# Node pass of the second layer: residual add moved from TensorE to GpSimd and PSUM evacuation reordered; edge pass: the two mask semaphores separated

A Trainium2 kernel in raw Bass, reviewed for correctness before it was run.

## The reference

~~~python
import numpy as np
import jax
import jax.numpy as jnp
def _softmax(x, axis=-1):
    return jax.nn.softmax(x, axis=axis)
def _gelu(x):
    return jax.nn.gelu(x, approximate=True)
def _silu(x):
    return jax.nn.silu(x)
def _sigmoid(x):
    return jax.nn.sigmoid(x)
def _layernorm(x, axis=-1, eps=1e-05):
    m = jnp.mean(x, axis=axis, keepdims=True)
    v = jnp.var(x, axis=axis, keepdims=True)
    return (x - m) / jnp.sqrt(v + eps)
def _scatter_add(tgt, idx, src, axis=0):
    return tgt.at[idx].add(src)
def _segment_sum(src, seg, n):
    return jax.ops.segment_sum(src, seg, n)
kernel_name = 'mk_gnn_preln_d2_gnn_r64_351d27'
def setup_inputs(seed: int=0):
    np.random.seed(seed)
    _w = jnp.asarray
    def _rec_inputs():
        import jax
        import jax.numpy as jnp
        _gk = jax.random.key(seed)
        x = -0.0001006 + 1 * jax.random.normal(jax.random.fold_in(_gk, 1), (50000, 96), jnp.float32)
        src = jax.random.randint(jax.random.fold_in(_gk, 2), (25000,), 0, 50000, jnp.int32)
        dst = jax.random.randint(jax.random.fold_in(_gk, 3), (25000,), 0, 50000, jnp.int32)
        _o = jnp.argsort(dst, stable=True)
        src = src[_o]
        dst = dst[_o]
        edge_attr_96 = -4.21973e-05 + 0.999841 * jax.random.normal(jax.random.fold_in(_gk, 12), (25000, 96), jnp.float32)
        return (x, src, dst, edge_attr_96)
    x, src, dst, edge_attr_96 = _rec_inputs()
    def _L0_gnn_setup():
        import jax, jax.numpy as jnp
        import numpy as np
        N = 50000
        E = 12500
        D = 96
        H = 4
        L = 2
        NEG_SLOPE = 0.2
        EPS_BN = 1e-05
        def _gat_layer(x, src, dst, W, a_src, a_dst, b):
            h = (x @ W).reshape(N, H, D)
            alpha_src = jnp.einsum('nhd,hd->nh', h, a_src)
            alpha_dst = jnp.einsum('nhd,hd->nh', h, a_dst)
            e = jax.nn.leaky_relu(alpha_src[src] + alpha_dst[dst], NEG_SLOPE)
            m = jax.ops.segment_max(e, dst, num_segments=N)
            p = jnp.exp(e - m[dst])
            denom = jax.ops.segment_sum(p, dst, num_segments=N)
            alpha = p / (denom[dst] + 1e-16)
            msg = h[src] * alpha[:, :, None]
            out = jax.ops.segment_sum(msg, dst, num_segments=N)
            return out.mean(axis=1) + b
        key = jax.random.key(seed)
        ks = jax.random.split(key, 8)
        x = jax.random.normal(ks[0], (N, D), dtype=jnp.float32)
        edge_index = jax.random.randint(ks[1], (2, E), 0, N, dtype=jnp.int64)
        W = jax.random.normal(ks[2], (L, D, H * D), dtype=jnp.float32) / np.sqrt(D).astype(np.float32)
        att_src = jax.random.normal(ks[3], (L, H, D), dtype=jnp.float32) * 0.1
        att_dst = jax.random.normal(ks[4], (L, H, D), dtype=jnp.float32) * 0.1
        bias = jnp.zeros((L, D), dtype=jnp.float32)
        gamma = jnp.ones((L, D), dtype=jnp.float32)
        beta = jnp.zeros((L, D), dtype=jnp.float32)
        return dict(x=x, edge_index=edge_index, W=W, att_src=att_src, att_dst=att_dst, bias=bias, gamma=gamma, beta=beta)
    _L0_gnn_all = _L0_gnn_setup()
    _L0_gnn_in = {k: v for k, v in _L0_gnn_all.items() if k in ('W', 'att_src', 'att_dst', 'bias', 'gamma', 'beta')}
    del _L0_gnn_all
    def _L1_gnn_setup():
        import jax, jax.numpy as jnp
        import numpy as np
        N_NODES = 50000
        N_EDGES = 12500
        EMB = 96
        HID = 2 * EMB
        key = jax.random.key(seed)
        ks = jax.random.split(key, 8)
        h = jax.random.normal(ks[0], (N_NODES, EMB), dtype=jnp.float32)
        edge_attr = jax.random.normal(ks[1], (N_EDGES, EMB), dtype=jnp.float32)
        src = jax.random.randint(ks[2], (N_EDGES,), 0, N_NODES, dtype=jnp.int32)
        dst = jax.random.randint(ks[3], (N_EDGES,), 0, N_NODES, dtype=jnp.int32)
        W1 = jax.random.normal(ks[4], (EMB, HID), dtype=jnp.float32) * (1.0 / np.sqrt(EMB))
        b1 = jnp.zeros((HID,), dtype=jnp.float32)
        W2 = jax.random.normal(ks[5], (HID, EMB), dtype=jnp.float32) * (1.0 / np.sqrt(HID))
        b2 = jnp.zeros((EMB,), dtype=jnp.float32)
        eps = jnp.zeros((1,), dtype=jnp.float32)
        return {'h': h, 'edge_attr': edge_attr, 'src': src, 'dst': dst, 'W1': W1, 'b1': b1, 'W2': W2, 'b2': b2, 'eps': eps}
    _L1_gnn_all = _L1_gnn_setup()
    _L1_gnn_in = {k: v for k, v in _L1_gnn_all.items() if k in ('W1', 'b1', 'W2', 'b2', 'eps')}
    del _L1_gnn_all
    return {'x': x, 'src': src, 'dst': dst, 'edge_attr_96': edge_attr_96, 'L0_gnn_W': _L0_gnn_in['W'], 'L0_gnn_att_src': _L0_gnn_in['att_src'], 'L0_gnn_att_dst': _L0_gnn_in['att_dst'], 'L0_gnn_bias': _L0_gnn_in['bias'], 'L0_gnn_gamma': _L0_gnn_in['gamma'], 'L0_gnn_beta': _L0_gnn_in['beta'], 'L1_gnn_W1': _L1_gnn_in['W1'], 'L1_gnn_b1': _L1_gnn_in['b1'], 'L1_gnn_W2': _L1_gnn_in['W2'], 'L1_gnn_b2': _L1_gnn_in['b2'], 'L1_gnn_eps': _L1_gnn_in['eps']}
def reference(x, src, dst, edge_attr_96, L0_gnn_W, L0_gnn_att_src, L0_gnn_att_dst, L0_gnn_bias, L0_gnn_gamma, L0_gnn_beta, L1_gnn_W1, L1_gnn_b1, L1_gnn_W2, L1_gnn_b2, L1_gnn_eps):
    import jax
    import jax.numpy as jnp
    def _L0_gnn_ref(x, edge_index, W, att_src, att_dst, bias, gamma, beta):
        import jax, jax.numpy as jnp
        import numpy as np
        N = 50000
        E = 12500
        D = 96
        H = 4
        L = 2
        NEG_SLOPE = 0.2
        EPS_BN = 1e-05
        def _gat_layer(x, src, dst, W, a_src, a_dst, b):
            h = (x @ W).reshape(N, H, D)
            alpha_src = jnp.einsum('nhd,hd->nh', h, a_src)
            alpha_dst = jnp.einsum('nhd,hd->nh', h, a_dst)
            e = jax.nn.leaky_relu(alpha_src[src] + alpha_dst[dst], NEG_SLOPE)
            m = jax.ops.segment_max(e, dst, num_segments=N)
            p = jnp.exp(e - m[dst])
            denom = jax.ops.segment_sum(p, dst, num_segments=N)
            alpha = p / (denom[dst] + 1e-16)
            msg = h[src] * alpha[:, :, None]
            out = jax.ops.segment_sum(msg, dst, num_segments=N)
            return out.mean(axis=1) + b
        loops = jnp.arange(N, dtype=edge_index.dtype)
        ei = jnp.concatenate([edge_index, jnp.stack([loops, loops])], axis=1)
        src, dst = (ei[0], ei[1])
        for l in range(L):
            x_res = x
            out = _gat_layer(x, src, dst, W[l], att_src[l], att_dst[l], bias[l])
            mu = out.mean(axis=0)
            var = out.var(axis=0)
            out = (out - mu) / jnp.sqrt(var + EPS_BN) * gamma[l] + beta[l]
            x = jax.nn.relu(out) + x_res
        return x
    def _L1_gnn_ref(h, edge_attr, src, dst, W1, b1, W2, b2, eps):
        import jax, jax.numpy as jnp
        import numpy as np
        N_NODES = 50000
        N_EDGES = 12500
        EMB = 96
        HID = 2 * EMB
        m = h[src] + edge_attr
        aggr = jax.ops.segment_sum(m, dst, num_segments=N_NODES)
        hidden = jax.nn.relu(aggr @ W1 + b1)
        mlp_out = hidden @ W2 + b2
        out = (1.0 + eps[0]) * h + mlp_out
        return out
    edge_index = jnp.stack([src, dst])
    h = jnp.maximum(_layernorm(x, axis=-1), 0.0)
    x = x + _L0_gnn_ref(h, edge_index, L0_gnn_W, L0_gnn_att_src, L0_gnn_att_dst, L0_gnn_bias, L0_gnn_gamma, L0_gnn_beta)
    h = jnp.maximum(_layernorm(x, axis=-1), 0.0)
    x = x + _L1_gnn_ref(h, edge_attr_96, src, dst, L1_gnn_W1, L1_gnn_b1, L1_gnn_W2, L1_gnn_b2, L1_gnn_eps)
    return x
_drawn_inputs = setup_inputs
def setup_inputs(seed=0):
    import zlib
    import numpy as np
    out = dict(_drawn_inputs(seed))
    spreads = {'L0_gnn_bias': (0.0, 0.8),
     'L0_gnn_gamma': (1.0, 0.2),
     'L0_gnn_beta': (0.0, 0.1),
     'L1_gnn_b1': (0.0, 0.338),
     'L1_gnn_b2': (0.0, 0.1)}
    factors = {}
    for name, (base, spread) in spreads.items():
        noise = np.random.default_rng([zlib.crc32(name.encode()), seed]).standard_normal(out[name].shape)
        drawn = base * np.exp(spread * noise) if base else spread * noise
        out[name] = jnp.asarray(drawn.astype(out[name].dtype))
    for name, factor in factors.items():
        out[name] = (out[name] * factor).astype(out[name].dtype)
    return out
~~~

## The kernel before

This version passed the check below.

Parts that the change does not touch are left out, as marked.

~~~python
import concourse.bass as bass
import concourse.mybir as mybir
from contextlib import ExitStack
fp32 = mybir.dt.float32
i32 = mybir.dt.int32
ALU = mybir.AluOpType
ACT = mybir.ActivationFunctionType
AX = mybir.AxisListType
N, E, D, H = 50000, 25000, 96, 4
LAYERS = 2
P = 125
CHUNKS = 20
TILES = 20
ET = TILES // 2
NODES_C = N // CHUNKS
EDGES_C = E // CHUNKS
EDGE_TILES = E // P
COLS = TILES * P
TG = 4
GROUPS = TILES // TG
RG = 5
RGROUPS = TILES // RG
LANES = H * CHUNKS
HD = H * D
SLOPE, EPS, TINY = 0.2, 1e-05, 1e-16
BIG = 1.0e30
# ... lines 27 to 46 left out
class Stage(ExitStack):
# ... lines 48 to 50 left out
    def sb(self, name, shape, dt=fp32):
        return self.enter_context(self.nc.sbuf_tensor(f"{self.tag}_{name}", list(shape), dt))
    def pair(self, name, shape, dt=fp32):
        return [self.sb(f"{name}{b}", shape, dt) for b in range(2)]
    def bank(self, name):
        return self.enter_context(self.nc.psum_tensor(f"{self.tag}_{name}", [P, 512], fp32))
    def sem(self, name):
        self.used.append(self.nc.alloc_semaphore(f"{self.tag}_{name}"))
# ... lines 59 to 219 left out
class Layernorm:
    STEPS = 4
# ... lines 222 to 273 left out
def first_layer(nc, K, A):
    x_nodes = A["x"].rearrange("(c p j) f -> c p (j f)", c=CHUNKS, p=P)
    out0_nodes = K.out[0].rearrange("(c p j) f -> c p (j f)", c=CHUNKS, p=P)
    with Stage(nc, "first") as st:
        sb, pair, bank, sem, sems = st.sb, st.pair, st.bank, st.sem, st.sems
        NODE, EDGE = 0, 1
# ... lines 280 to 447 left out
def edge_softmax(nc, K, l):
    with Stage(nc, f"softmax{l}") as st:
        sb, pair, bank, sem, sems = st.sb, st.pair, st.bank, st.sem, st.sems
        LE = (LANES, EDGES_C)
# ... lines 452 to 462 left out
        FOUR = (4, 4, 2)
        SCANS = 5
        @block.tensor
        def _(pe):
# ... lines 467 to 478 left out
            for s in range(SCANS):
# ... lines 480 to 484 left out
                off = 0 if forward else 1
                nc.tensor.transpose(link_col[0:LANES, 0:1], links[0:1, off:off + LANES], K.eye[0:1, 0:1]).then_inc(col_done, 1)
            pe.wait_ge(alpha_ready, 1)
            for k, lanes in enumerate((prob, own_prob)):
# ... lines 489 to 560 left out
def aggregate(nc, K, l):
    V = H * D
    with Stage(nc, f"aggr{l}") as st:
# ... lines 564 to 583 left out
        def _(sp):
# ... lines 585 to 588 left out
            def body(c, b, i):
                wait(sp, dst_done, (c - 1) * ET)
                sp.sem_inc(sp_go, 1)
                sp.dma_start(xT[b][:, :], K.pairT[l][c]).then_inc(loaded[b], 16)
                wait(sp, masks_ready, (c - 1) * (ET // 2))
                sp.sem_inc(sp_go, 1)
                sp.dma_start(dst_row[b][:, :, :].rearrange("p j e -> p (j e)"),
                             bc(K.dst_rows[c].unsqueeze(0), [P, EDGES_C])).then_inc(row_loaded[b], 16)
                if not first(c):
                    store(c - 1, 1 - b)
# ... lines 599 to 605 left out
        def _(pool):
            def scatter(c, b, i):
                wait(pool, scattered[b], i * (16 * ET))
                pool.sem_inc(pool_go, 1)
                pool.tensor_copy(index[b][:, :], K.tail_i[:, bass.ds(c * ET, ET)]).then_inc(index_ready, 1)
                pool.wait_ge(index_ready, c + 1)
                for j in range(ET):
                    wait(pool, out_evac, c * ET + (j + 1))
                    pool.sem_inc(pool_go, 1)
                    pool.indirect_dma_start(K.out[l][:, :], bass.IndirectOffsetOnAxis(index[b][:, j:j + 1], 0),
                                            out_row[b][:, j, :], None, bounds_check=N - 1,
                                            oob_is_err=False).then_inc(scattered[b], 16)
            def body(c, b, i):
                if not first(c):
# ... lines 620 to 625 left out
        def _(dve):
# ... lines 627 to 634 left out
            def masks(c, b, j):
# ... lines 636 to 638 left out
                nc.vector.tensor_tensor(carry[b][:, j:j + 2, :], rows,
                                        bc(K.prev_last[:, at].unsqueeze(2), [P, 2, P]), ALU.is_equal).then_inc(masks_ready, 1)
            def body(c, b, i):
                wait(dve, src_prod, (c - 1) * ET)
                wait(dve, dst_prod, (c - 1) * ET)
                nc.vector.tensor_copy(alpha[b][:, :, :], K.alpha_flat[:, :, bass.ds(c * ET, ET)]).then_inc(alpha_ready, 1)
                wait(dve, alpha_ready, c + 1)
                for j in range(ET):
# ... lines 647 to 649 left out
                    nc.vector.tensor_tensor(prod[q][:, 0:H, :], src_v[s][0:P, 0:V].rearrange("p (h f) -> p h f", h=H),
                                            bc(alpha[b][:, 0:H, j].unsqueeze(2), [P, H, D]), ALU.mult).then_inc(src_prod, 1)
                    if j or not first(c):
                        add_heads(*earlier(c, b, j, 1))
# ... lines 654 to 686 left out
        def _(pe):
            def run_sums(c, b, j):
                s, q = j % 2, place(b, j)
                if j % 2 == 0:
                    wait(pe, masks_ready, c * (ET // 2) + (j // 2 + 1))
                wait(pe, part_ready, c * ET + (j + 1))
                wait(pe, out_evac, c * ET + (j - 1))
# ... lines 694 to 696 left out
                nc.tensor.matmul(sums[s][0:P, 0:D], lhsT=carry[b][:, j, :], rhs=before,
                                 start=False, stop=True).then_inc(sums_done, 1)
            def body(c, b, i):
                wait(pe, loaded[b], i * 16 + 16)
                for j in range(ET):
                    s = j % 2
                    wait(pe, src_prod, c * ET + (j - 1))
                    nc.tensor.matmul(src_v[s][0:P, 0:V], lhsT=xT[b][:, j * P:(j + 1) * P], rhs=K.w[l][:, :],
                                     start=True, stop=True).then_inc(src_done, 1)
                    wait(pe, dst_prod, c * ET + (j - 1))
                    nc.tensor.matmul(dst_v[s][0:P, 0:V], lhsT=xT[b][:, (ET + j) * P:(ET + j + 1) * P], rhs=K.w[l][:, :],
                                     start=True, stop=True).then_inc(dst_done, 1)
                    if j >= 2 or not first(c):
                        run_sums(*earlier(c, b, j, 2))
# ... lines 711 to 714 left out
def batch_norm(nc, K, l):
    nodes = K.out[l].rearrange("(c p j) f -> c p (j f)", c=CHUNKS, p=P)
    BANKS, BUFFERS = 8, 4
    with Stage(nc, f"norm{l}") as st:
# ... lines 719 to 729 left out
        def _(sp):
            def body(c, b, i):
                wait(sp, t_done, (c - 3) * GROUPS)
                sp.sem_inc(sp_go, 1)
                dma_rows(sp, flat(row[b][:, :, :]), nodes[c], loaded[b])
# ... lines 735 to 738 left out
        def _(pe):
            def body(c, b, i):
                wait(pe, loaded[b], i * 32 + 32)
                for g in range(GROUPS):
                    wait(pe, t_used, c * GROUPS + (1 if g == 4 else g + 1 - 2 * GROUPS if g else 5 - 2 * GROUPS))
                    for k in range(TG):
                        last = nc.tensor.transpose(turned[place(b, g)][0:D, k * P:(k + 1) * P],
                                                   row[b][:, g * TG + k, :], K.eye[:, :])
                    last.then_inc(t_done, 1)
            over_chunks(pe, body, BUFFERS)
        @block.scalar
# ... lines 750 to 753 left out
        def _(dve):
            def body(c, b, i):
                for g in range(GROUPS):
                    wait(dve, t_done, c * GROUPS + (g + 1))
                    nc.vector.bn_stats(stats[:, bass.ds(c * GROUPS + g, 1), :].rearrange("p a s -> p (a s)"),
                                       turned[place(b, g)][0:D, 0:TG * P]).then_inc(t_used, 1)
# ... lines 760 to 770 left out
def second_layer(nc, K, A):
    out0_nodes = K.out[0].rearrange("(c p j) f -> c p (j f)", c=CHUNKS, p=P)
    out1_nodes = K.out[1].rearrange("(c p j) f -> c p (j f)", c=CHUNKS, p=P)
    NODE, EDGE = 0, 1
    with Stage(nc, "second") as st:
# ... lines 776 to 794 left out
        def _(sp):
            def load(c, b, i):
                wait(sp, t_done, bank_no(c - 2, NODE, GROUPS))
                sp.sem_inc(sp_go, 1)
                dma_rows(sp, flat(row[NODE][b][:, :, :]), out0_nodes[c], row_loaded[NODE][b])
                wait(sp, res_stored[NODE][b], i * 16)
                sp.sem_inc(sp_go, 1)
                wait(sp, rows_done, c * RGROUPS - RGROUPS)
                sp.sem_inc(sp_go, 1)
                sp.dma_start(resT[NODE][b][:, :], K.h0T[c]).then_inc(res_loaded[NODE][b], 16)
                wait(sp, t_done, bank_no(c - 2, EDGE, GROUPS))
                sp.sem_inc(sp_go, 1)
                dma_rows(sp, flat(row[EDGE][b][:, ET:TILES, :]), K.out_pairs[0][c], row_loaded[EDGE][b])
# ... lines 808 to 812 left out
            def store(c, b):
                wait(sp, added[NODE], c + 1)
                sp.sem_inc(sp_go, 1)
                sp.dma_start(K.x1T[c], resT[NODE][b][:, :]).then_inc(res_stored[NODE][b], 16)
                wait(sp, added[EDGE], c + 1)
                sp.sem_inc(sp_go, 1)
                sp.dma_start(K.pairT[1][c], resT[EDGE][b][:, :]).then_inc(res_stored[EDGE][b], 16)
                wait(sp, rows_evac, c * RGROUPS + RGROUPS)
                sp.sem_inc(sp_go, 1)
                dma_rows(sp, out1_nodes[c], out_row[b][:, :], rows_stored[b])
# ... lines 823 to 833 left out
        def _(pool):
            def body(c, b, i):
                wait(pool, gathered[b], i * (16 * ET))
                wait(pool, t_done, bank_no(c - 2, EDGE, GROUPS))
                pool.sem_inc(pool_go, 1)
                pool.tensor_copy(index[b][:, :], K.src_i[:, bass.ds(c * ET, ET)]).then_inc(index_ready, 1)
                pool.wait_ge(index_ready, c + 1)
                pool.sem_inc(pool_go, 1)
                for j in range(ET):
                    pool.indirect_dma_start(row[EDGE][b][:, j, :], None, K.out[0][:, :],
                                            bass.IndirectOffsetOnAxis(index[b][:, j:j + 1], 0)).then_inc(gathered[b], 16)
            over_chunks(pool, body)
        @block.tensor
# ... lines 847 to 860 left out
        def _(act):
            def affine_relu(kind, c, b):
                wait(act, added[kind], c)
                for g in range(GROUPS):
                    wait(act, t_done, bank_no(c, kind, g + 1))
                    nc.scalar.activation(actT[kind][:, g * TG * P:(g + 1) * TG * P],
                                         turned[turn_bank(b, kind, g)][0:D, 0:TG * P], ACT.Relu,
                                         bias=K.shift[0][:, :], scale=K.scale[0][:, :]).then_inc(t_evac, 1)
            def body(c, b, i):
                affine_relu(NODE, c, b)
                affine_relu(EDGE, c, b)
                wait(act, rows_stored[b], i * 32)
                for k in range(RGROUPS):
                    wait(act, rows_done, c * RGROUPS + (k + 1))
                    nc.scalar.copy(out_row[b][:, k * RG * D:(k + 1) * RG * D], rows[k % 2][0:P, 0:RG * D]).then_inc(rows_evac, 1)
                wait(act, logit_done, c + 1)
                nc.scalar.copy(K.logits[:, :, bass.ds(c * ET, ET)],
# ... lines 878 to 880 left out
        def _(dve):
            def body(c, b, i):
                for kind in (NODE, EDGE):
                    wait(dve, res_loaded[kind][b], i * 16 + 16)
                    wait(dve, t_evac, bank_no(c, kind, GROUPS))
                    nc.vector.tensor_tensor(resT[kind][b][:, :], resT[kind][b][:, :], actT[kind][:, :],
                                            ALU.add).then_inc(added[kind], 1)
            over_chunks(dve, body)
def last_bank(c, g):
    return c * GROUPS + (0, 2 - GROUPS, 3 - GROUPS, 4 - GROUPS, 1)[g]
def third_nodes(nc, K, A):
    x_nodes = A["x"].rearrange("(c p j) f -> c p (j f)", c=CHUNKS, p=P)
    out1_nodes = K.out[1].rearrange("(c p j) f -> c p (j f)", c=CHUNKS, p=P)
    y_nodes = K.y.rearrange("(c p j) f -> c p (j f)", c=CHUNKS, p=P)
    with Stage(nc, "nodes") as st:
        sb, pair, bank, sem, sems = st.sb, st.pair, st.bank, st.sem, st.sems
        row, xrow = pair("row", [P, TILES, D]), pair("xrow", [P, TILES, D])
        resT = pair("resT", [D, COLS])
        actT = sb("actT", [D, COLS])
        ysum, norm, final = (pair(n, [P, TILES, D]) for n in ("ysum", "norm", "final"))
        ln = Layernorm(nc, st, "ln")
        src_row = pair("src_row", [P, ET, D])
        index = pair("index", [P, ET], i32)
        turned = [bank(f"turned{k}") for k in range(4)]
        yp = [bank(f"yp{k}") for k in range(4)]
        row_in, res_in, x_in, y_out, gathered, src_out = (
            sems(n) for n in ("row_in", "res_in", "x_in", "y_out", "gathered", "src_out"))
        t_done, t_evac, added, y_done, y_evac, relu_done, final_half, final_ready, pool_go, index_ready, sp_go = (
            sem(n) for n in ("t_done", "t_evac", "added", "y_done", "y_evac", "relu_done", "final_half", "final_ready",
                             "pool_go", "index_ready", "sp_go"))
        block = st.enter_context(nc.Block())
        @block.sync
        def _(sp):
            def store(c, b):
                wait(sp, final_ready, c + 1)
                sp.sem_inc(sp_go, 1)
                dma_rows(sp, y_nodes[c], flat(final[b][:, :, :]), y_out[b])
            def store_src(c, b, i):
                wait(sp, gathered[b], i * (16 * ET) + 16 * ET)
                sp.sem_inc(sp_go, 1)
                dma_rows(sp, K.src_rows[c], flat(src_row[b][:, :, :]), src_out[b])
            def body(c, b, i):
                wait(sp, t_done, (c - 1) * GROUPS)
                sp.sem_inc(sp_go, 1)
                dma_rows(sp, flat(row[b][:, :, :]), out1_nodes[c], row_in[b])
                wait(sp, y_done, (c - 1) * RGROUPS)
                sp.sem_inc(sp_go, 1)
                sp.dma_start(resT[b][:, :], K.x1T[c]).then_inc(res_in[b], 16)
                dma_rows(sp, flat(xrow[b][:, :, :]), x_nodes[c], x_in[b])
                if not first(c):
                    store_src(c - 1, 1 - b, i if b else i - 1)
                if not first(c, 2):
                    store(c - 3, 1 - b)
            over_chunks(sp, body)
            store_src(CHUNKS - 1, 1, CHUNKS // 2 - 1)
            for c in (CHUNKS - 3, CHUNKS - 2, CHUNKS - 1):
                store(c, c % 2)
            for b in range(2):
                sp.wait_ge(y_out[b], 32 * CHUNKS // 2)
                sp.wait_ge(src_out[b], 32 * CHUNKS // 2)
        @block.gpsimd
        def _(pool):
            def body(c, b, i):
                wait(pool, src_out[b], i * 32)
                pool.sem_inc(pool_go, 1)
                pool.tensor_copy(index[b][:, :], K.src_i[:, bass.ds(c * ET, ET)]).then_inc(index_ready, 1)
                pool.wait_ge(index_ready, c + 1)
                pool.sem_inc(pool_go, 1)
                for j in range(ET):
                    pool.indirect_dma_start(src_row[b][:, j, :], None, K.out[1][:, :],
                                            bass.IndirectOffsetOnAxis(index[b][:, j:j + 1], 0)).then_inc(gathered[b], 16)
            over_chunks(pool, body)
        @block.tensor
        def _(pe):
            def add_x(c, b, i):
                wait(pe, x_in[b], i * 32 + 32)
                wait(pe, added, c + 1)
                for k in range(RGROUPS):
                    wait(pe, y_evac, c * RGROUPS + (k + 1 - RGROUPS))
                    nc.tensor.matmul(yp[k][0:P, 0:RG * D], lhsT=K.eye[:, :], rhs=flat(xrow[b][:, k * RG:(k + 1) * RG, :]),
                                     start=True, stop=False)
                    for r in range(RG):
                        j = k * RG + r
                        last = nc.tensor.matmul(yp[k][0:P, r * D:(r + 1) * D], lhsT=resT[b][:, j * P:(j + 1) * P],
                                                rhs=K.eye[0:D, 0:D], start=False, stop=(r == RG - 1))
                    last.then_inc(y_done, 1)
            def body(c, b, i):
                wait(pe, row_in[b], i * 32 + 32)
                for g in range(GROUPS):
                    wait(pe, t_evac, last_bank(c, g))
                    for k in range(TG):
                        last = nc.tensor.transpose(turned[g % 4][0:D, k * P:(k + 1) * P], row[b][:, g * TG + k, :], K.eye[:, :])
                    last.then_inc(t_done, 1)
                if not first(c):
                    add_x(c - 1, 1 - b, i if b else i - 1)
            over_chunks(pe, body)
            add_x(CHUNKS - 1, 1, CHUNKS // 2 - 1)
        @block.scalar
        def _(act):
            def relu(c, b):
                for g in range(GROUPS):
                    wait(act, ln.normed, c * GROUPS + (g + 1))
                    rows = flat(norm[b][:, g * TG:(g + 1) * TG, :])
                    nc.scalar.activation(rows, rows, ACT.Relu).then_inc(relu_done, 1)
            def copy_out(c, b):
                wait(act, final_ready, c - 1)
                for k in range(RGROUPS):
                    wait(act, y_done, c * RGROUPS + (k + 1))
                    nc.scalar.copy(flat(ysum[b][:, k * RG:(k + 1) * RG, :]), yp[k][0:P, 0:RG * D]).then_inc(y_evac, 1)
            def body(c, b, i):
                wait(act, added, c)
                for g in range(GROUPS):
                    wait(act, t_done, c * GROUPS + (g + 1))
                    nc.scalar.activation(actT[:, g * TG * P:(g + 1) * TG * P], turned[g % 4][0:D, 0:TG * P], ACT.Relu,
                                         bias=K.shift[1][:, :], scale=K.scale[1][:, :]).then_inc(t_evac, 1)
                if not first(c, 1):
                    ln.root(act, K, c - 2)
                if not first(c):
                    copy_out(c - 1, 1 - b)
                if not first(c, 1):
                    relu(c - 2, b)
            over_chunks(act, body)
            ln.root(act, K, CHUNKS - 2)
            copy_out(CHUNKS - 1, 1)
            relu(CHUNKS - 2, 0)
            ln.root(act, K, CHUNKS - 1)
            relu(CHUNKS - 1, 1)
        @block.vector
        def _(dve):
            def finish(c, b, i):
                wait(dve, relu_done, c * GROUPS + GROUPS)
                wait(dve, y_out[b], i * 32)
                nc.vector.scalar_tensor_tensor(final[b][:, :, :], norm[b][:, :, :], K.eps1[:, :],
                                               ysum[b][:, :, :], ALU.mult, ALU.add).then_inc(final_half, 1)
                wait(dve, final_half, c + 1)
                nc.vector.tensor_tensor(final[b][:, :, :], final[b][:, :, :],
                                        bc(K.mlp_empty[:, :].unsqueeze(1), [P, TILES, D]), ALU.add).then_inc(final_ready, 1)
            def layernorm(c, b):
                wait(dve, y_evac, c * RGROUPS + RGROUPS)
                ln.statistics(dve, ysum[b], c)
                ln.factors(dve, c)
                ln.apply(dve, ysum[b], norm[b], c)
            def body(c, b, i):
                if not first(c, 2):
                    finish(c - 3, 1 - b, i - 1 if b else i - 2)
                wait(dve, res_in[b], i * 16 + 16)
                wait(dve, t_evac, c * GROUPS + GROUPS)
                nc.vector.tensor_tensor(resT[b][:, :], resT[b][:, :], actT[:, :], ALU.add).then_inc(added, 1)
                if not first(c, 1):
                    layernorm(c - 2, b)
            over_chunks(dve, body)
            finish(CHUNKS - 3, 1, CHUNKS // 2 - 2)
            layernorm(CHUNKS - 2, 0)
            finish(CHUNKS - 2, 0, CHUNKS // 2 - 1)
            layernorm(CHUNKS - 1, 1)
            finish(CHUNKS - 1, 1, CHUNKS // 2 - 1)
def third_edges(nc, K, A):
    attr = K.attr.rearrange("(c j p) f -> c p j f", c=CHUNKS, p=P)
    HG = (TG, TG, ET - 2 * TG)
    with Stage(nc, "edges") as st:
        sb, pair, bank, sem, sems = st.sb, st.pair, st.bank, st.sem, st.sems
        row, xrow = pair("row", [P, TILES, D]), pair("xrow", [P, TILES, D])
        resT = pair("resT", [D, COLS])
        actT = sb("actT", [D, COLS])
        ysum, norm = pair("ysum", [P, TILES, D]), pair("norm", [P, TILES, D])
        ln = Layernorm(nc, st, "ln")
        msg = pair("msg", [P, ET, D])
        dst_row = sb("dst_row", [P, ET, P], i32)
        same = pair("same", [P, ET, P])
        go_on = pair("go_on", [D, ET, P])
        aggr = pair("aggr", [D, EDGES_C])
        hidden = sb("hidden", [D, 2, EDGES_C])
        base_row = pair("base_row", [P, ET, D])
        final = pair("final", [P, ET, D])
        index = pair("index", [P, ET], i32)
        turned = [bank("turned0"), bank("turned1")]
        ap = [bank(f"ap{q}") for q in range(len(HG))]
        hp = [bank("hp0"), bank("hp1")]
        mp = [bank("mp0"), hp[1]]
        row_in, res_in, x_in, ea_in, scattered = (sems(n) for n in ("row_in", "res_in", "x_in", "ea_in", "scattered"))
        dr_in = sem("dr_in")
        t_done, t_evac, added, y_done, y_sum, masks_ready, msg_ready, ap_done, aggr_ready = (
            sem(n) for n in ("t_done", "t_evac", "added", "y_done", "y_sum", "masks_ready", "msg_ready", "ap_done", "aggr_ready"))
        hp_done, hid_ready, mp_done, final_ready, blank, base_half, base_ready, pool_go, index_ready, sp_go = (
            sem(n) for n in ("hp_done", "hid_ready", "mp_done", "final_ready", "blank", "base_half", "base_ready",
                             "pool_go", "index_ready", "sp_go"))
        LAST = CHUNKS // 2 - 1
        SRC_GROUPS = -(-ET // TG)
        block = st.enter_context(nc.Block())
        @block.sync
        def _(sp):
            def load(c, b):
                wait(sp, t_done, (c - 1) * GROUPS)
                sp.sem_inc(sp_go, 1)
                dma_rows(sp, flat(row[b][:, 0:ET, :]), K.src_rows[c], row_in[b])
                dma_rows(sp, flat(row[b][:, ET:TILES, :]), K.out_pairs[1][c], row_in[b])
                wait(sp, y_done, (c - 1) * RGROUPS)
                sp.sem_inc(sp_go, 1)
                sp.dma_start(resT[b][:, :], K.pairT[1][c]).then_inc(res_in[b], 16)
                wait(sp, y_sum, (c - 1) * RGROUPS)
                sp.sem_inc(sp_go, 1)
                dma_rows(sp, flat(xrow[b][:, :, :]), K.raw_pairs[c], x_in[b])
            def load_edges(c, b):
                wait(sp, masks_ready, c)
                sp.sem_inc(sp_go, 1)
                sp.dma_start(dst_row[:, :, :].rearrange("p j e -> p (j e)"),
                             bc(K.dst_rows[c].unsqueeze(0), [P, EDGES_C])).then_inc(dr_in, 16)
                wait(sp, ap_done, (c - 1) * len(HG))
                sp.sem_inc(sp_go, 1)
                dma_rows(sp, msg[b][:, :, :], attr[c], ea_in[b])
            def body(c, b, i):
                load(c, b)
                if not first(c):
                    load_edges(c - 1, 1 - b)
            over_chunks(sp, body)
            load_edges(CHUNKS - 1, 1)
        @block.gpsimd
        def _(pool):
            def messages(c, b, i):
                wait(pool, ea_in[b], i * 32 + 32)
                wait(pool, ln.normed, c * GROUPS + SRC_GROUPS)
                pool.sem_inc(pool_go, 1)
                pool.tensor_tensor(flat(msg[b][:, :, :]), flat(norm[b][:, 0:ET, :]), flat(msg[b][:, :, :]),
                                   ALU.add).then_inc(msg_ready, 1)
            def add_b2(c, b):
                wait(pool, y_sum, c * RGROUPS + RGROUPS)
                wait(pool, final_ready, (c - 1) * 2)
                pool.sem_inc(pool_go, 1)
                pool.tensor_tensor(base_row[b][:, :, :], ysum[b][:, ET:TILES, :],
                                   bc(K.b2b[:, :].unsqueeze(1), [P, ET, D]), ALU.add).then_inc(base_half, 1)
            def scatter(c, b, i):
                wait(pool, scattered[b], i * (16 * ET))
                pool.sem_inc(pool_go, 1)
                pool.tensor_copy(index[b][:, :], K.tail_i[:, bass.ds(c * ET, ET)]).then_inc(index_ready, 1)
                pool.wait_ge(index_ready, c + 1)
                wait(pool, final_ready, c * 2 + 2)
                pool.sem_inc(pool_go, 1)
                for j in range(ET):
                    pool.indirect_dma_start(K.y[:, :], bass.IndirectOffsetOnAxis(index[b][:, j:j + 1], 0),
                                            final[b][:, j, :], None, bounds_check=N - 1,
                                            oob_is_err=False).then_inc(scattered[b], 16)
            def body(c, b, i):
                if not first(c):
                    messages(c - 1, 1 - b, i if b else i - 1)
                    add_b2(c - 1, 1 - b)
                if not first(c, 2):
                    scatter(c - 3, 1 - b, i - 1 if b else i - 2)
            over_chunks(pool, body)
            messages(CHUNKS - 1, 1, LAST)
            add_b2(CHUNKS - 1, 1)
            scatter(CHUNKS - 3, 1, LAST - 1)
            scatter(CHUNKS - 2, 0, LAST)
            scatter(CHUNKS - 1, 1, LAST)
            for b in range(2):
                pool.wait_ge(scattered[b], 16 * ET * CHUNKS // 2)
        @block.tensor
        def _(pe):
            def run_sums(c, b):
                wait(pe, msg_ready, c + 1)
                wait(pe, masks_ready, c + 1)
                wait(pe, aggr_ready, c * ET)
                at = 0
                for q, cnt in enumerate(HG):
                    for j in range(at, at + cnt):
                        last = nc.tensor.matmul(ap[q][0:D, (j - at) * P:(j - at + 1) * P], lhsT=msg[b][:, j, :],
                                                rhs=same[b][:, j, :], start=True, stop=True)
                    last.then_inc(ap_done, 1)
                    at += cnt
            def hide(c, b):
                wait(pe, final_ready, c * 2)
                at = 0
                for q, cnt in enumerate(HG):
                    wait(pe, aggr_ready, c * ET + (at + cnt))
                    for half in range(2):
                        wait(pe, hid_ready, c * 6 + (2 * q + half - 1))
                        nc.tensor.matmul(hp[half][0:D, 0:cnt * P], lhsT=K.w1[:, half * D:(half + 1) * D],
                                         rhs=aggr[b][:, at * P:(at + cnt) * P], start=True, stop=True).then_inc(hp_done, 1)
                    at += cnt
            def mlp(c):
                wait(pe, hid_ready, c * 6 + 6)
                for k in range(2):
                    if k == 0:
                        wait(pe, final_ready, c * 2 - 1)
                    for r in range(RG):
                        j = k * RG + r
# ... lines 1166 to 1169 left out
            def turn(c, b, i):
                wait(pe, row_in[b], i * 64 + 64)
                for g in range(GROUPS):
                    if g < 2:
                        wait(pe, y_sum, c * RGROUPS + (g - 1))
                    else:
                        wait(pe, t_evac, c * GROUPS + (g - 1))
                    for k in range(TG):
                        last = nc.tensor.transpose(turned[g % 2][0:D, k * P:(k + 1) * P],
                                                   row[b][:, g * TG + k, :], K.eye[:, :])
                    last.then_inc(t_done, 1)
            def turn_back(c, b):
                wait(pe, added, c + 1)
                for k in range(RGROUPS):
                    if k >= 2:
                        wait(pe, y_sum, c * RGROUPS + (k - 1))
                    for r in range(RG):
                        j = k * RG + r
                        last = nc.tensor.matmul(turned[k % 2][0:P, r * D:(r + 1) * D], lhsT=resT[b][:, j * P:(j + 1) * P],
                                                rhs=K.eye[0:D, 0:D], start=True, stop=True)
                    last.then_inc(y_done, 1)
            def body(c, b, i):
                if not first(c, 1):
# ... lines 1193 to 1206 left out
        def _(act):
# ... lines 1208 to 1216 left out
            def apply(c, b):
                wait(act, base_ready, c - 1)
                wait(act, msg_ready, c - 1)
                ln.apply_relu(act, ysum[b], norm[b], c)
            def body(c, b, i):
                wait(act, added, c)
                for g in range(GROUPS):
                    wait(act, t_done, c * GROUPS + (g + 1))
                    nc.scalar.activation(actT[:, g * TG * P:(g + 1) * TG * P], turned[g % 2][0:D, 0:TG * P],
                                         ACT.Relu, bias=K.shift[1][:, :], scale=K.scale[1][:, :]).then_inc(t_evac, 1)
                if not first(c):
                    apply(c - 1, 1 - b)
                if not first(c, 1):
                    hide(c - 2, b)
                ln.root(act, K, c)
            over_chunks(act, body)
            apply(CHUNKS - 1, 1)
            hide(CHUNKS - 2, 0)
            hide(CHUNKS - 1, 1)
        @block.vector
        def _(dve):
            def mask_same(c, b):
                wait(dve, dr_in, c * 16 + 16)
                wait(dve, aggr_ready, (c - 1) * ET)
                nc.vector.tensor_tensor(same[b][:, :, :], dst_row[:, :, :],
                                        bc(K.dst_f[:, bass.ds(c * ET, ET)].unsqueeze(2), [P, ET, P]), ALU.is_equal)
            def mask_go_on(c, b):
                nc.vector.tensor_tensor(go_on[b][:, :, :], dst_row[0:D, :, :],
                                        bc(K.prev_b[:, bass.ds(c * ET, ET)].unsqueeze(2), [D, ET, P]),
                                        ALU.is_equal).then_inc(masks_ready, 1)
            def sums(c, b):
                wait(dve, hp_done, c * 6 - 6)
                for j in range(ET):
                    if j % TG == 0:
                        wait(dve, ap_done, c * len(HG) + (j // TG + 1))
                    wait(dve, aggr_ready, c * ET + j)
                    before = aggr[b][:, j * P - 1:j * P] if j else aggr[1 - b][:, EDGES_C - 1:EDGES_C]
                    nc.vector.scalar_tensor_tensor(aggr[b][:, j * P:(j + 1) * P], go_on[b][:, j, :], before,
                                                   ap[j // TG][0:D, (j % TG) * P:(j % TG + 1) * P], ALU.mult,
                                                   ALU.add).then_inc(aggr_ready, 1)
            def base(c, b):
                wait(dve, ln.normed, c * GROUPS + GROUPS)
                wait(dve, base_half, c + 1)
                nc.vector.scalar_tensor_tensor(base_row[b][:, :, :], norm[b][:, ET:TILES, :], K.eps1[:, :],
                                               base_row[b][:, :, :], ALU.mult, ALU.add).then_inc(base_ready, 1)
            def finish(c, b, i):
                wait(dve, scattered[b], i * (16 * ET))
                wait(dve, base_ready, c + 1)
                for k in range(2):
                    wait(dve, mp_done, c * 2 + (k + 1))
                    nc.vector.tensor_tensor(flat(final[b][:, k * RG:(k + 1) * RG, :]), mp[k][0:P, 0:RG * D],
                                            flat(base_row[b][:, k * RG:(k + 1) * RG, :]), ALU.add).then_inc(final_ready, 1)
            def body(c, b, i):
                if not first(c, 1):
# ... lines 1271 to 1273 left out
                wait(dve, res_in[b], i * 16 + 16)
                wait(dve, t_evac, c * GROUPS + GROUPS)
                nc.vector.tensor_tensor(resT[b][:, :], resT[b][:, :], actT[:, :], ALU.add).then_inc(added, 1)
                if not first(c, 2):
                    finish(c - 3, 1 - b, i - 1 if b else i - 2)
                wait(dve, x_in[b], i * 32 + 32)
                wait(dve, base_ready, c - 1)
                for k in range(RGROUPS):
                    wait(dve, y_done, c * RGROUPS + (k + 1))
                    nc.vector.tensor_tensor(flat(ysum[b][:, k * RG:(k + 1) * RG, :]), turned[k % 2][0:P, 0:RG * D],
                                            flat(xrow[b][:, k * RG:(k + 1) * RG, :]), ALU.add).then_inc(y_sum, 1)
                wait(dve, y_sum, c * RGROUPS + RGROUPS)
                ln.statistics(dve, ysum[b], c)
                if not first(c):
# ... lines 1288 to 1301 left out
def build(nc, A, y):
    K = Core()
# ... lines 1304 to 1306 left out
    def dram(name, shape):
        return nc.dram_tensor(name, shape, fp32, kind="Internal").ap()
# ... lines 1309 to 1344 left out
_INS = ["x", "src", "dst", "edge_attr_96", "L0_gnn_W", "L0_gnn_att_src", "L0_gnn_att_dst", "L0_gnn_bias",
        "L0_gnn_gamma", "L0_gnn_beta", "L1_gnn_W1", "L1_gnn_b1", "L1_gnn_W2", "L1_gnn_b2", "L1_gnn_eps"]
def kernel(**inputs):
# ... lines 1348 to 1352 left out
    for name in _INS:
        a = np.ascontiguousarray(inputs[name])
        arrays[f"in_{name}"] = a
        A[name] = nc.dram_tensor(f"in_{name}", a.shape, mybir.dt.from_np(a.dtype), kind="ExternalInput").ap()
    y = nc.dram_tensor("out_0", (N, D), fp32, kind="ExternalOutput").ap()
# ... lines 1358 to 1361 left out
~~~

## The change

In `third_nodes`, TensorE no longer adds `x` through an identity matmul. It only turns `resT` back into rows, ScalarE evacuates those rows to `ysum`, and GpSimd adds `xrow` in place before VectorE starts the layernorm. ScalarE also copies out three of the four banks before it takes the square root for the older chunk, so TensorE and GpSimd get their data sooner. In `third_edges`, the single `masks_ready` becomes `same_ready` and `go_on_ready`, so the segment matmuls can start as soon as the mask they read exists.

~~~diff
--- before.py
+++ after.py
@@ -904,11 +904,11 @@
         turned = [bank(f"turned{k}") for k in range(4)]
         yp = [bank(f"yp{k}") for k in range(4)]
         row_in, res_in, x_in, y_out, gathered, src_out = (
             sems(n) for n in ("row_in", "res_in", "x_in", "y_out", "gathered", "src_out"))
-        t_done, t_evac, added, y_done, y_evac, relu_done, final_half, final_ready, pool_go, index_ready, sp_go = (
+        t_done, t_evac, added, y_done, y_evac, relu_done, final_half, final_ready, pool_go, index_ready, x_added, sp_go = (
             sem(n) for n in ("t_done", "t_evac", "added", "y_done", "y_evac", "relu_done", "final_half", "final_ready",
-                             "pool_go", "index_ready", "sp_go"))
+                             "pool_go", "index_ready", "x_added", "sp_go"))
         block = st.enter_context(nc.Block())
         @block.sync
         def _(sp):
             def store(c, b):
@@ -925,8 +925,10 @@
                 dma_rows(sp, flat(row[b][:, :, :]), out1_nodes[c], row_in[b])
                 wait(sp, y_done, (c - 1) * RGROUPS)
                 sp.sem_inc(sp_go, 1)
                 sp.dma_start(resT[b][:, :], K.x1T[c]).then_inc(res_in[b], 16)
+                wait(sp, x_added, c - 1)
+                sp.sem_inc(sp_go, 1)
                 dma_rows(sp, flat(xrow[b][:, :, :]), x_nodes[c], x_in[b])
                 if not first(c):
                     store_src(c - 1, 1 - b, i if b else i - 1)
                 if not first(c, 2):
@@ -939,8 +941,13 @@
                 sp.wait_ge(y_out[b], 32 * CHUNKS // 2)
                 sp.wait_ge(src_out[b], 32 * CHUNKS // 2)
         @block.gpsimd
         def _(pool):
+            def add_x(c, b, i):
+                wait(pool, x_in[b], i * 32 + 32)
+                wait(pool, y_evac, c * RGROUPS + RGROUPS)
+                pool.sem_inc(pool_go, 1)
+                pool.tensor_tensor(ysum[b][:, :, :], ysum[b][:, :, :], xrow[b][:, :, :], ALU.add).then_inc(x_added, 1)
             def body(c, b, i):
                 wait(pool, src_out[b], i * 32)
                 pool.sem_inc(pool_go, 1)
                 pool.tensor_copy(index[b][:, :], K.src_i[:, bass.ds(c * ET, ET)]).then_inc(index_ready, 1)
@@ -948,22 +955,22 @@
                 pool.sem_inc(pool_go, 1)
                 for j in range(ET):
                     pool.indirect_dma_start(src_row[b][:, j, :], None, K.out[1][:, :],
                                             bass.IndirectOffsetOnAxis(index[b][:, j:j + 1], 0)).then_inc(gathered[b], 16)
+                if not first(c):
+                    add_x(c - 1, 1 - b, i if b else i - 1)
             over_chunks(pool, body)
+            add_x(CHUNKS - 1, 1, CHUNKS // 2 - 1)
         @block.tensor
         def _(pe):
-            def add_x(c, b, i):
-                wait(pe, x_in[b], i * 32 + 32)
+            def turn_back(c, b):
                 wait(pe, added, c + 1)
                 for k in range(RGROUPS):
                     wait(pe, y_evac, c * RGROUPS + (k + 1 - RGROUPS))
-                    nc.tensor.matmul(yp[k][0:P, 0:RG * D], lhsT=K.eye[:, :], rhs=flat(xrow[b][:, k * RG:(k + 1) * RG, :]),
-                                     start=True, stop=False)
                     for r in range(RG):
                         j = k * RG + r
                         last = nc.tensor.matmul(yp[k][0:P, r * D:(r + 1) * D], lhsT=resT[b][:, j * P:(j + 1) * P],
-                                                rhs=K.eye[0:D, 0:D], start=False, stop=(r == RG - 1))
+                                                rhs=K.eye[0:D, 0:D], start=True, stop=True)
                     last.then_inc(y_done, 1)
             def body(c, b, i):
                 wait(pe, row_in[b], i * 32 + 32)
                 for g in range(GROUPS):
@@ -971,38 +978,40 @@
                     for k in range(TG):
                         last = nc.tensor.transpose(turned[g % 4][0:D, k * P:(k + 1) * P], row[b][:, g * TG + k, :], K.eye[:, :])
                     last.then_inc(t_done, 1)
                 if not first(c):
-                    add_x(c - 1, 1 - b, i if b else i - 1)
+                    turn_back(c - 1, 1 - b)
             over_chunks(pe, body)
-            add_x(CHUNKS - 1, 1, CHUNKS // 2 - 1)
+            turn_back(CHUNKS - 1, 1)
         @block.scalar
         def _(act):
             def relu(c, b):
                 for g in range(GROUPS):
                     wait(act, ln.normed, c * GROUPS + (g + 1))
                     rows = flat(norm[b][:, g * TG:(g + 1) * TG, :])
                     nc.scalar.activation(rows, rows, ACT.Relu).then_inc(relu_done, 1)
-            def copy_out(c, b):
+            def copy_out(c, b, banks):
                 wait(act, final_ready, c - 1)
-                for k in range(RGROUPS):
+                for k in banks:
                     wait(act, y_done, c * RGROUPS + (k + 1))
                     nc.scalar.copy(flat(ysum[b][:, k * RG:(k + 1) * RG, :]), yp[k][0:P, 0:RG * D]).then_inc(y_evac, 1)
             def body(c, b, i):
                 wait(act, added, c)
                 for g in range(GROUPS):
                     wait(act, t_done, c * GROUPS + (g + 1))
                     nc.scalar.activation(actT[:, g * TG * P:(g + 1) * TG * P], turned[g % 4][0:D, 0:TG * P], ACT.Relu,
                                          bias=K.shift[1][:, :], scale=K.scale[1][:, :]).then_inc(t_evac, 1)
+                if not first(c):
+                    copy_out(c - 1, 1 - b, range(RGROUPS - 1))
                 if not first(c, 1):
                     ln.root(act, K, c - 2)
                 if not first(c):
-                    copy_out(c - 1, 1 - b)
+                    copy_out(c - 1, 1 - b, (RGROUPS - 1,))
                 if not first(c, 1):
                     relu(c - 2, b)
             over_chunks(act, body)
             ln.root(act, K, CHUNKS - 2)
-            copy_out(CHUNKS - 1, 1)
+            copy_out(CHUNKS - 1, 1, range(RGROUPS))
             relu(CHUNKS - 2, 0)
             ln.root(act, K, CHUNKS - 1)
             relu(CHUNKS - 1, 1)
         @block.vector
@@ -1015,9 +1024,9 @@
                 wait(dve, final_half, c + 1)
                 nc.vector.tensor_tensor(final[b][:, :, :], final[b][:, :, :],
                                         bc(K.mlp_empty[:, :].unsqueeze(1), [P, TILES, D]), ALU.add).then_inc(final_ready, 1)
             def layernorm(c, b):
-                wait(dve, y_evac, c * RGROUPS + RGROUPS)
+                wait(dve, x_added, c + 1)
                 ln.statistics(dve, ysum[b], c)
                 ln.factors(dve, c)
                 ln.apply(dve, ysum[b], norm[b], c)
             def body(c, b, i):
@@ -1057,11 +1066,11 @@
         ap = [bank(f"ap{q}") for q in range(len(HG))]
         hp = [bank("hp0"), bank("hp1")]
         mp = [bank("mp0"), hp[1]]
         row_in, res_in, x_in, ea_in, scattered = (sems(n) for n in ("row_in", "res_in", "x_in", "ea_in", "scattered"))
-        dr_in = sem("dr_in")
-        t_done, t_evac, added, y_done, y_sum, masks_ready, msg_ready, ap_done, aggr_ready = (
-            sem(n) for n in ("t_done", "t_evac", "added", "y_done", "y_sum", "masks_ready", "msg_ready", "ap_done", "aggr_ready"))
+        dr_in, same_ready, go_on_ready = sem("dr_in"), sem("same_ready"), sem("go_on_ready")
+        t_done, t_evac, added, y_done, y_sum, msg_ready, ap_done, aggr_ready = (
+            sem(n) for n in ("t_done", "t_evac", "added", "y_done", "y_sum", "msg_ready", "ap_done", "aggr_ready"))
         hp_done, hid_ready, mp_done, final_ready, blank, base_half, base_ready, pool_go, index_ready, sp_go = (
             sem(n) for n in ("hp_done", "hid_ready", "mp_done", "final_ready", "blank", "base_half", "base_ready",
                              "pool_go", "index_ready", "sp_go"))
         LAST = CHUNKS // 2 - 1
@@ -1080,9 +1089,9 @@
                 wait(sp, y_sum, (c - 1) * RGROUPS)
                 sp.sem_inc(sp_go, 1)
                 dma_rows(sp, flat(xrow[b][:, :, :]), K.raw_pairs[c], x_in[b])
             def load_edges(c, b):
-                wait(sp, masks_ready, c)
+                wait(sp, go_on_ready, c)
                 sp.sem_inc(sp_go, 1)
                 sp.dma_start(dst_row[:, :, :].rearrange("p j e -> p (j e)"),
                              bc(K.dst_rows[c].unsqueeze(0), [P, EDGES_C])).then_inc(dr_in, 16)
                 wait(sp, ap_done, (c - 1) * len(HG))
@@ -1136,9 +1145,9 @@
         @block.tensor
         def _(pe):
             def run_sums(c, b):
                 wait(pe, msg_ready, c + 1)
-                wait(pe, masks_ready, c + 1)
+                wait(pe, same_ready, c + 1)
                 wait(pe, aggr_ready, c * ET)
                 at = 0
                 for q, cnt in enumerate(HG):
                     for j in range(at, at + cnt):
@@ -1238,14 +1247,16 @@
             def mask_same(c, b):
                 wait(dve, dr_in, c * 16 + 16)
                 wait(dve, aggr_ready, (c - 1) * ET)
                 nc.vector.tensor_tensor(same[b][:, :, :], dst_row[:, :, :],
-                                        bc(K.dst_f[:, bass.ds(c * ET, ET)].unsqueeze(2), [P, ET, P]), ALU.is_equal)
+                                        bc(K.dst_f[:, bass.ds(c * ET, ET)].unsqueeze(2), [P, ET, P]),
+                                        ALU.is_equal).then_inc(same_ready, 1)
             def mask_go_on(c, b):
                 nc.vector.tensor_tensor(go_on[b][:, :, :], dst_row[0:D, :, :],
                                         bc(K.prev_b[:, bass.ds(c * ET, ET)].unsqueeze(2), [D, ET, P]),
-                                        ALU.is_equal).then_inc(masks_ready, 1)
+                                        ALU.is_equal).then_inc(go_on_ready, 1)
             def sums(c, b):
+                wait(dve, go_on_ready, c + 1)
                 wait(dve, hp_done, c * 6 - 6)
                 for j in range(ET):
                     if j % TG == 0:
                         wait(dve, ap_done, c * len(HG) + (j // TG + 1))
~~~

## The check

The check is the build for the chip, then a run in the instruction-level simulator with its race detector on. The run must end, and the outputs must be finite and agree with the reference within bounds. The ways it can end:

A. it passes
B. a data race: two accesses to the same memory (SBUF, PSUM or DRAM) that nothing orders, a PSUM bank conflict among them
C. a semaphore race: a wait that different increments can meet, or an increment or clear that is not ordered with a wait and can change what the wait sees
D. deadlock or hang: instructions wait on each other for ever, whether the build finds the cycle, the simulator stops, or the run times out
E. NaN or inf turns up in an output or on the way
F. wrong values: finite, but they differ from the reference by more than the check allows
G. a read of memory that was never written or still holds another tile's data, or an access out of bounds
H. the build refuses the kernel: no space, an operand or instruction that the hardware rules do not allow, or a check of the builder such as low-precision accumulation
I. the chip stops the program with an error

## The review, before the run

**`ysum` (most changed buffer).** ScalarE writes it, GpSimd adds in place, and VectorE reads it in `layernorm` and `finish`.
- ScalarE to GpSimd is ordered by `wait(pool, y_evac, c * RGROUPS + RGROUPS)`. Each chunk gives four increments, banks 0 to 2 and then 3, so the target means all four copies.
- GpSimd to VectorE is ordered by `wait(dve, x_added, c + 1)`, one increment per chunk.
- For reuse, `copy_out(c)` waits `final_ready >= c - 1`. That means `finish(c-2)` is done, which follows `layernorm(c-2)` and so `add_x(c-2)`. Both halves of the split copy carry this wait.

**`xrow`.** The reader is now GpSimd, so `y_done` no longer protects the reload. The new `wait(sp, x_added, c - 1)` does: the load for chunk c needs `add_x(c-2)`, which is increment number c-1. The same chain puts Pool's wait on `x_in[b]` before the next increments of that semaphore. The trip index `i if b else i - 1` is right for both parities, and the tail call waits 9*32+32 = 320 = 10*32.

**`resT`.** Its reload still waits `y_done >= (c-1)*4`, and TensorE is still its last reader.

**PSUM `yp`.** Four banks plus four `turned` banks make eight. Bank k is rewritten after `y_evac >= c*4 + k + 1 - 4`, which is its copy in the previous chunk. Five matmuls with `start=True, stop=True` write disjoint columns of one bank. The Trainium skill's PSUM page says a start clears flags, not data, and nothing accumulates here. `turn_back` in `third_edges` already uses this form.

**Deadlock in `third_nodes`, body(c).**
- ScalarE's early `copy_out(c-1)` needs `finish(c-3)`, the first item of VectorE body(c). That needs `relu(c-3)` from ScalarE body(c-1).
- It also needs `turn_back(c-1)`, which needs `added >= c` and the evacuation of c-2, both from body(c-1).
- `ln.root(c-2)` needs `layernorm(c-2)`, hence `add_x(c-2)` from Pool body(c-1). That needs bank 3 of c-2, copied in ScalarE body(c-1) after `ln.root(c-3)`. Each dependency goes back a trip.
- SP issues row(c) and resT(c) before it waits for `x_added`, and that wait needs only body(c-1) work.
- Pool issues the gathers for c before `add_x(c-1)`, so the gathers that `store_src` waits for are not blocked behind it.
- The tail runs root 18, copy 19, relu 18, root 19, relu 19 against finish 17, layernorm 18, finish 18, layernorm 19, finish 19. It closes, with `x_added` reaching 20.

**Masks in `third_edges`.**
- `same` is read by TensorE after `same_ready >= c + 1`. Its rewrite still waits `aggr_ready >= (c-1)*ET`, which follows the matmuls of c-2.
- `go_on` used to be ordered for `sums` through TensorE: `masks_ready`, then `ap_done`. That path is gone, and `wait(dve, go_on_ready, c + 1)` at the head of `sums` replaces it. VectorE needs such a wait even against its own earlier write.
- `mask_go_on(c)` had to precede `sums(c)` in program order already, so the self-wait cannot block.
- `dst_row` has one buffer. Its reload waits `go_on_ready >= c`, the later of its two readers; in-order VectorE completion covers `mask_same`, as it did before.
- `ap`, `hp`, `mp` and `turned` have their own waits (`aggr_ready`, `hid_ready`, `final_ready`, `y_sum`), so none depends on TensorE's later start.

**Semaphores.** Each new one has a single incrementing engine and is waited to its final value of 20. They are allocated through `st.sem` like the others.

**Numerics, shapes and legality.** The sum `resT^T + x` is unchanged, in fp32. All three operands of the GpSimd add are SBUF `[125, 20, 96]`, and no PSUM operand is involved. The in-place elementwise form matches `messages`.

**Least trust.** The hidden call sites of `mask_same`, `mask_go_on` and `run_sums`, and the `Layernorm` body. The last bank is still copied after `ln.root`, so VectorE keeps the same transitive order behind ScalarE as before.

Chances: A 0.88, B 0.05, C 0.01, D 0.03, E 0.005, F 0.01, G 0.005, H 0.01, I 0.00.

Forecast: A

## The result

The version passed the check.

## Why

The evidence is two passing runs: the version before and the version after. No run with a part left out is shown, so each slip below is reasoned from the code and marked "not run".

**The reload of `xrow`.** Before the change TensorE read `xrow`, and `wait(sp, y_done, (c - 1) * RGROUPS)` covered that read. GpSimd is now the reader, and it starts only after `wait(pool, y_evac, c * RGROUPS + RGROUPS)`, which is later than `y_done`. The added `wait(sp, x_added, c - 1)` closes this. Loading chunk c needs c-1 increments, so `add_x(c-2)`, the last reader of that buffer, is done. Without the line, the DMA could write `xrow[b]` while GpSimd was still reading it, which is a data race (not run).

**`ysum` across three engines.** Four `y_evac` increments per chunk put all four ScalarE copies before the in-place add. `wait(dve, x_added, c + 1)` puts the add before `ln.statistics`. Had the old `y_evac` wait stayed in `layernorm`, VectorE could have read while GpSimd wrote (not run). Reuse is held by `wait(act, final_ready, c - 1)`, which follows `finish(c-2)`; both halves of the split `copy_out` run it.

**PSUM `yp`.** With the identity matmul gone, nothing opens the bank for the others, so each of the five matmuls now has `start=True, stop=True`. They write disjoint columns of 96, 480 in all, and none adds to another. The Trainium skill's page "PSUM — Partial Sum Buffer" says a start clears the status bits and leaves the data, so columns already written survive. Had `start=False` stayed, on a chip the matmuls of a later chunk would have added to the earlier chunk's sums (not run).

**`go_on` in `third_edges`.** `sums` used to get its order through TensorE: `masks_ready`, then `run_sums`, then `ap_done`. After the split TensorE waits only for `same_ready`, so `ap_done` says nothing about `go_on`. The added `wait(dve, go_on_ready, c + 1)` gives `sums` this order directly. The page "VectorE: DVE Perf Modes" says that program order alone does not make a same-engine read after write safe. The wait cannot hang: under the old chain `sums(c)` already needed `mask_go_on(c)` finished, that version ended, and the diff does not alter the call order.

**`dst_row`.** It has one buffer and two readers. `wait(sp, go_on_ready, c)` replaces the wait on `masks_ready`, and both are raised by the same instruction in `mask_go_on`. This order is therefore the old one renamed.

**No cycle in `third_nodes`.** In ScalarE's code, `copy_out(c - 1, 1 - b, range(RGROUPS - 1))` now stands before `ln.root(act, K, c - 2)`. The copies need `finish(c-3)`, which opens VectorE's `body(c)` and needs `relu(c-3)` from ScalarE's `body(c-1)`. The root needs `layernorm(c-2)`, hence `add_x(c-2)`, whose last bank was copied in ScalarE's `body(c-1)`. The copies also need `turn_back(c-1)`, and `layernorm(c-2)` stands after the `resT` add of chunk c; in their engines' code both come after waits on `t_evac` of chunk c, whose evacuations stand before the copies in ScalarE's `body(c)`. So neither the copies nor the root needs anything that stands later in ScalarE's `body(c)`.

**Not settled.** The body of `Layernorm`, the loop helper and some call sites are left out above. Why the last bank is still copied after `ln.root` is not shown, nor what would happen if all four went first. No timing is printed, so whether the change is faster is unknown.

## On a chip

A simulator pass does not show what the new GpSimd add costs beside VectorE: the Trainium skill's page "SBUF — State Buffer" says the two share an SBUF port pair and the later one can block fully, and no chip run is shown. From the code, `x_added` and `go_on_ready` rest on semaphores and not on timing, so nothing shown gives a reason to expect different values on a chip.

## The review in hindsight

The forecast was right. The step that decided it was asking, for each wait that was removed, renamed or left behind by a moved read, which order it had carried besides the obvious one. For `xrow` the review says "`y_done` no longer protects the reload" and then finds the new `x_added` wait with the right count. For `go_on` it notes that the order held through TensorE and finds its replacement at the head of `sums`.

The hang analysis reached the right end. It named the item each reordered ScalarE step waits for and traced it back to the preceding trip. It does not say that `turn_back(c-1)` and `layernorm(c-2)` also come after waits on evacuations of the current trip; those stand first in ScalarE's `body(c)`, so no cycle follows.

The review names the hidden call sites as the place of least trust. It could have reduced that doubt further for `third_edges`: the diff leaves those call sites as they were, and the old chain from `masks_ready` to `ap_done` already forced `mask_go_on(c)` ahead of `sums(c)` in a version that passed. The review uses the second half of this argument but does not say the first.

## What to carry to other kernels

When a read moves from one engine to another, look up every wait that used to cover that buffer's reload, and check that it now follows the new reader; here `y_done` no longer did and `x_added` had to take over. When one semaphore is split in two, list the orders it carried indirectly through a third engine, and give each one that no other wait still covers its own wait, even on the engine that did the write. When the matmul that opened an accumulation is removed, work out the start flags of the rest again; here each could take `start=True` because none adds to another.
